# A change to a kernel

A Trainium2 kernel in raw Bass. Each change is traced through the code before it is run; then its result is given, and at the end why.

## The inputs

The reference program's inputs, by name, type and shape:

~~~text
L0_attn_u: float32 [8, 512, 128]
L0_attn_dt: float32 [64]
L0_attn_A: float32 [64]
L0_attn_Bmat: float32 [128, 64]
L0_attn_C: float32 [64, 128]
L0_attn_D: float32 [128]
L0_attn_norm_w: float32 [128]
L0_ffn_w_red: float32 [128, 16]
L0_ffn_wg: float32 [8, 16]
L0_ffn_W1: float32 [8, 128, 256]
L0_ffn_b1: float32 [8, 256]
L0_ffn_W2: float32 [8, 256, 128]
L0_ffn_b2: float32 [8, 128]
L0_c: float32 [8, 128]
L0_wmod: float32 [128, 768]
L1_attn_Wq: float32 [1024, 128]
L1_attn_Wk: float32 [1024, 128]
L1_attn_Wv: float32 [1024, 128]
L1_attn_Wlr: float32 [32, 128]
L1_attn_Wbeta: float32 [32, 128]
L1_attn_Wo: float32 [128, 1024]
L1_attn_W_in_init: float32 [1, 64, 16, 64]
L1_attn_W_out_init: float32 [1, 64, 16, 64]
L1_ffn_Wg: float32 [128, 8]
L1_ffn_W1: float32 [8, 128, 512]
L1_ffn_b1: float32 [8, 512]
L1_ffn_W2: float32 [8, 512, 128]
L1_ffn_b2: float32 [8, 128]
L1_c: float32 [8, 128]
L1_wmod: float32 [128, 768]
~~~

## The kernel

This version passes the check below. Parts that the changes do not touch are left out, as marked.

~~~python
from contextlib import ExitStack
import concourse.bass as bass
from concourse import mybir
ALU = mybir.AluOpType
ACT = mybir.ActivationFunctionType
AX_X = mybir.AxisListType.X
F32 = mybir.dt.float32
BF16 = mybir.dt.bfloat16
I32 = mybir.dt.int32
ds = bass.ds
P = 128
B, L, C = 8, 512, 128
BP = B // 2
CH = 64
NC = L // CH
T = BP * NC
W8 = NC * C
S = 64
E = 8
F0 = 256
F1 = 512
CAP = 256
H, D = 16, 64
HP = H // 2
HD = H * D
TILES0 = T + E
GRP = 4
ACT_TILES = 5
LN_ONCE = (0, 1, 2, 6)
LN_EPS, RMS_EPS = 1e-5, 1e-6
BASE_LR, BASE_WD = 0.001, 0.9
SA, CA, GA, SB, CB, GB = range(6)
class Chain:
    def __init__(self, eng, sem):
        self.eng, self.sem, self.base, self.k = eng, sem, 0, 0
    def link(self, ins):
        ins.then_inc(self.sem, 1)
        self.k += 1
        self.eng.wait_ge(self.sem, self.base + self.k)
    def enter(self, i, per):
        self.outer, self.per = self.base + self.k, per
        self.base, self.k = self.outer + i * per, 0
    def step(self):
        assert self.k == self.per, (self.k, self.per)
        self.base, self.k = self.outer, 0
    def leave(self, n):
        if self.k:
            self.step()
        self.base = self.outer + n * self.per
def program(nc, A):
    ctx = ExitStack()
    with ctx:
        def sb(name, shape, dt=F32):
            return ctx.enter_context(nc.sbuf_tensor(name, shape, dt))
        def sem(name):
            return ctx.enter_context(nc.semaphore(name))
        x_sb = sb("x_sb", [P, T * C])
        mod = [sb(f"mod{l}", [P, BP * 6 * C]) for l in range(2)]
        ident = sb("ident", [P, P])
        ones_f = sb("ones_f", [P, P])
        hT = sb("hT", [P, (T + 1) * P])
        w_qkv = sb("w_qkv", [P, 3 * HD])
        w_o = sb("w_o", [P, HP * C])
        small = sb("small", [P, 512])
        masks = sb("masks", [P, 4 * P], BF16)
        before, before_own, all_ones, own_ones = (masks[:, n * P:(n + 1) * P] for n in range(4))
        iota_b = sb("iota_b", [P, CAP], BF16)
        consts = sb("consts", [P, 128])
        iota_t, first_w, edges, tile_no = (consts[:, a:b] for a, b in ((0, 40), (40, 48), (56, 88), (88, 120)))
        part_no, batch_bit = consts[:, 120:121], consts[:, 121:122]
        arena = sb("arena", [P, 31744])
        def view(at, n, dt=F32):
            v = arena[:, at:at + n]
            return v if dt is F32 else v.bitcast(dt)
        sums, var, rstd = small[:, 0:T], small[:, 32:32 + T], small[:, 64:64 + T]
        ln_eps, rms_eps = small[:, 96:97], small[:, 97:98]
        dt2, a2, dts, decay = (small[:, 98 + n:99 + n] for n in range(4))
        dt_terms = small[:, 102:106]
        psum = ctx.enter_context(nc.psum_tensor("psum", [P, 4096], F32))
        ps = [psum[:, 1024 * i:1024 * (i + 1)] for i in (0, 2, 1, 3)]
        xc = view(0, T * C)
        sq = view(4096, T * C)
        stats = view(8192, 6 * T)
        spread = view(8384, 3 * T)
        yg = [view(8704 + 1024 * u, W8) for u in range(2)]
        states = [view(12800 + L * u, L) for u in range(2)]
        xs = [view(10752 + 1024 * u, W8) for u in range(2)]
        a_bc = view(15872, L)
        nb = view(16384, S)
        bmat = view(16448, S)
        normw = view(16512, 1)
        cmat = view(16576, C)
        d_row = view(13824, 4 * C)
        ct = view(17000, 16)
        cth = view(17016, 16)
        st = [view(17100 + 512 * l, 512) for l in range(2)]
        wm = [view(18200 + 768 * l, 768) for l in range(2)]
        w1a, w2a, b1a, b2a = view(12288, E * F0), view(14336, E * F0), view(16384, E * F0), view(18432, E * C)
        logits, shifted, e_exp, pick, onehot, cum, rank = (view(19456 + 256 * n, T * E) for n in range(7))
        onehot_b = view(21504, T * E // 2, BF16)
        n_cmp = view(21632, 320)
        tile_hot = view(21952, T * 40)
        w_gate, wg_n, wg_s, wg_t, wred_t = view(23232, E), view(23240, 16), view(23256, 16), view(23272, E), view(23280, C)
        r_hot = view(0, T * P // 2, BF16)
        t_rhs = view(2048, T * 80 // 2, BF16)
        gx = [view(4096 + 512 * u, GRP * C) for u in range(2)]
        xg = view(5120, GRP * C)
        hb = view(5632, GRP * F0)
        hgT = view(6656, GRP * F0)
        o_st = [view(7680 + 512 * u, GRP * C) for u in range(2)]
        back = [view(21504 + 1024 * u, W8) for u in range(2)]
        route = sb("route", [P, 1024])
        mx, m2, slot_f, tile_f, row_f, score, e_sum, n_tiles, t_end, t_start = (route[:, 32 * n:32 * n + 32] for n in range(10))
        wk, pos, e_of, keep = (route[:, 320 + 64 * n:384 + 64 * n] for n in range(4))
        id_f = route[:, 576:656]
        ids_i = route[:, 656:696].bitcast(I32)
        t_exp_i = route[:, 696:736].bitcast(I32)
        slot_i = route[:, 736:800].bitcast(I32)
        tile_i = route[:, 800:832].bitcast(I32)
        t_exp_f = route[:, 864:904]
        w1s = [view(12288 + 512 * u, F1) for u in range(2)]
        w2s = view(19840, E * F1)
        b1t, b2b = view(14336, E * 4), view(14400, E * C)
        wg1 = view(15424, E)
        lg1, sh1, pr1 = view(15488, 256), view(15744, 256), view(16000, 256)
        oh1 = view(16256, 512)
        ohb1 = view(16768, 256, BF16)
        run1 = view(17024, 512)
        rk1, scr1 = view(17536, 512), view(18048, 512)
        own_t, both_t, off1 = view(18560, 64), view(18624, 64), view(18688, 64)
        rhs1 = view(18752, 1024, BF16)
        numbers = view(17024, 512, BF16)
        cnt1 = view(19776, 16)
        pos_hot = view(0, T * P, BF16)
        gx1 = [view(4096 + 256 * u, 2 * C) for u in range(2)]
        xg1 = view(5120, 2 * C)
        hg1 = [view(5632 + 1024 * u, 4 * 2 * C) for u in range(2)]
        back1 = view(0, 2 * BP * W8)
        o1_st = [view(7680 + 256 * u, 2 * C) for u in range(2)]
        h_dram = [nc.dram_tensor(f"h_rows{f}", (B * L, C), F32, kind="Internal").ap() for f in range(2)]
        o_dram = nc.dram_tensor("o_rows", (TILES0 * P, C), F32, kind="Internal").ap()
        y_dram = nc.dram_tensor("y_rows", (P + 2 * B * L, C), F32, kind="Internal").ap()
        w_lb = view(14336, S)
        own_f, parity = view(12288, P), view(12416, P)
        tg = [view(16384 + 512 * u, 512) for u in range(2)]
        t_tok = view(17408, T * 2 * H)
        rate_sums = view(18432, 64)
        rate_diag = view(18496, 1024)
        rate_row, rate_pair, rate_half = small[:, 432:464], small[:, 464:480], small[:, 480:496]
        qk = [view(2048 * u, 2048) for u in range(2)]
        th = [view(4096 + 1024 * u, 1024) for u in range(2)]
        vT = [view(6144 + 1024 * u, 1024) for u in range(2)]
        v_tok = [view(8192 + 1024 * u, 1024) for u in range(2)]
        p_tok, k_tok, g_tok = view(10240, 1024), view(11264, 1024), view(12288, 1024)
        oT, w_outT = view(13312, 1024), view(14336, 1024)
        zs_at, eye_at = 15360, 23488
        zs = [view(zs_at + 2048 * u, 2048) for u in range(2)]
        wd, lr = view(19456, 1024), view(20480, 1024)
        eye = view(eye_at, D)
        w_in = [view(23552 + 2048 * bp, 1024) for bp in range(BP)]
        w_out = [view(24576 + 2048 * bp, 1024) for bp in range(BP)]
        y_gated = small[:, 128:256]
        z_max = small[:, 256:288]
        z_sum, z_rec = ([small[:, 288 + 64 * k + 32 * u:320 + 64 * k + 32 * u] for u in range(2)] for k in range(2))
        s_sum = small[:, 416:432]
        phase_end, passed = sem("phase_end"), sem("passed")
        x_in, c_in, wm_in, a0_in = sem("x_in"), sem("c_in"), sem("wm_in"), sem("a0_in")
        stats_done, difference_made = sem("stats_done"), sem("difference_made")
        consts_made, dve_step, pool_step = sem("consts_made"), sem("dve_step"), sem("pool_step")
        cond_tanh, cond_spread = sem("cond_tanh"), sem("cond_spread")
        mod_mm, mod_out = sem("mod_mm"), sem("mod_out")
        ln_var, ln_std, ln_rates, ln_normed, ln_scaled = (sem("ln_" + n) for n in ("var", "std", "rates", "normed", "scaled"))
        h_ready, h_turned, hT_ready = (sem(n) for n in ("h_ready", "h_turned", "hT_ready"))
        a0_exp, a0_par, a0_sq, a0_sum, a0_rms, a0_rec, a0_normed, a0_up, a0_scan, a0_spread, a0_y, a0_gated, a0_added = (
            sem("a0_" + n) for n in ("exp", "par", "sq", "sum", "rms", "rec", "normed", "up", "scan", "spread", "y", "gated", "added"))
        a1_w, wlb_in = sem("a1_w"), sem("wlb_in")
        rt_mm, rt_tanh, rt_sum, rt_spread, rt_wd, rt_lr, rt_tok, rt_tok_tanh = (
            sem("rt_" + n) for n in ("mm", "tanh", "sum", "spread", "wd", "lr", "tok", "tok_tanh"))
        pe_z, pe_a, pe_vt, pe_kt, pe_pv, pe_pq, pe_pk, pe_pt, pe_ow, pe_gout, pe_y, pe_gin = (
            sem("pe_" + n) for n in ("z", "a", "vt", "kt", "pv", "pq", "pk", "pt", "ow", "gout", "y", "gin"))
        w_set, eye_set = sem("w_set"), sem("eye_set")
        z_maxed, z_added, pa_done, s_done, am_done = (sem(n) for n in ("z_maxed", "z_added", "pa_done", "s_done", "am_done"))
        z_centered, z_summed, pk_norm, pq_norm, silu_q, silu_k, g_done, wout_new, y_scaled, win_new = (
            sem(n) for n in ("z_centered", "z_summed", "pk_norm", "pq_norm", "silu_q", "silu_k", "g_done", "wout_new", "y_scaled", "win_new"))
        z_exp, vT_out, tanh_q, tanh_k, vtok_out, ktok_out, ptok_out, oT_out, woutT_out = (
            sem(n) for n in ("z_exp", "vT_out", "tanh_q", "tanh_k", "vtok_out", "ktok_out", "ptok_out", "oT_out", "woutT_out"))
        v_scaled, k_scaled, wout_dec, win_dec, x_added = (sem(n) for n in ("v_scaled", "k_scaled", "wout_dec", "win_dec", "x_added"))
        h_stored = sem("h_stored")
        lg_mm, lg_out, ex_done, oh_done, cnt_done, rhs_ready, ids_mm, gw = (
            sem(n) for n in ("lg_mm", "lg_out", "ex_done", "oh_done", "cnt_done", "rhs_ready", "ids_mm", "gw"))
        f0_w, f1_b = sem("f0_w"), sem("f1_b")
        f1_w = [sem(f"f1_w{u}") for u in range(2)]
        y_zeroed, y_scattered, o1_free, y_sum, y_second, x_final = (
            sem(n) for n in ("y_zeroed", "y_scattered", "o1_free", "y_sum", "y_second", "x_final"))
        y_in = [sem(f"y_in{bp}") for bp in range(BP)]
        gathered = [sem(f"gathered{u}") for u in range(2)]
        x_turned, xg_ready, h_mm, hb_ready, hg_ready, hg_turned, hgT_ready, o_mm, o_ready = (
            sem("ex_" + n) for n in ("x_turned", "xg_ready", "h_mm", "hb_ready", "hg_ready", "hg_turned", "hgT_ready", "o_mm", "o_ready"))
        o_stored = [sem(f"o_stored{u}") for u in range(2)]
        back_in = [sem(f"back_in{u}") for u in range(2)]
        back_used, hot_made = sem("back_used"), sem("hot_made")
        out_sem = sem("out_sem")
        block = ctx.enter_context(nc.Block())
        def tiles(ap, i, n=NC):
            return ap[:, ds(i * (n * C), n * C)].rearrange("p (t c) -> p t c", c=C)
        def mod_of(l, bp, j):
            return mod[l][:, ds(bp * (6 * C) + j * C, C)]
        def over_tiles(ap, n=NC):
            return ap.unsqueeze(1).to_broadcast([P, n, C])
        def finish(eng, n):
            eng.drain().then_inc(phase_end, 1)
            eng.wait_ge(phase_end, 5 * n)
        def after(eng, sem, n):
            if n > 0:
                eng.wait_ge(sem, n)
        def tile_of(t):
            return t % BP * NC + t // BP
        def slot(r, j):
            return 4 * (j // 2) + 2 * r + j % 2
        def apart(eng):
            eng.sem_inc(passed, 1)
        def experts_of(eng, g):
            four = eng.value_load(t_exp_i[0:1, ds(g, 1)], min_val=0, max_val=E ** GRP - 1)
            return [((four >> (3 * t)) & (E - 1)).with_bounds(min_val=0, max_val=E - 1) for t in range(GRP)]
        @block.sync
        def _(sp):
            for b in range(B):
                bp, be = divmod(b, 2)
                sp.dma_start(x_sb[be * CH:(be + 1) * CH, bp * W8:(bp + 1) * W8].rearrange("p (t c) -> p t c", c=C),
                             A["L0_attn_u"][b].rearrange("(t p) c -> p t c", p=CH)).then_inc(x_in, 16)
            for l in range(2):
                sp.dma_start(ct[:, 8 * l:8 * l + 8], A[f"L{l}_cT"]).then_inc(c_in, 16)
                sp.dma_start(wm[l], A[f"L{l}_wmod"]).then_inc(wm_in, 16)
            col = lambda v: v.rearrange("(a b) -> a b", b=1)
            row = lambda v: v.rearrange("(a b) -> a b", a=1)
            for be in range(2):
                half = slice(be * S, be * S + S)
                sp.dma_start(dt2[half], col(A["L0_attn_dt"])).then_inc(a0_in, 16)
                sp.dma_start(a2[half], col(A["L0_attn_A"])).then_inc(a0_in, 16)
                sp.dma_start(cmat[half], A["L0_attn_C"]).then_inc(a0_in, 16)
            sp.dma_start(bmat, A["L0_attn_Bmat"]).then_inc(a0_in, 16)
            sp.dma_start(normw, col(A["L0_attn_norm_w"])).then_inc(a0_in, 16)
            sp.dma_start(d_row[0:1, :].rearrange("a (k c) -> a k c", c=C),
                         row(A["L0_attn_D"]).unsqueeze(1).to_broadcast([1, 4, C])).then_inc(a0_in, 16)
            sp.dma_start(wg_s[0:E, :], A["L0_ffn_wg"]).then_inc(gw, 16)
            sp.dma_start(wred_t[0:16, :], A["L0_ffn_w_redT"]).then_inc(gw, 16)
            for n, w in enumerate(("Wq", "Wk", "Wv")):
                sp.dma_start(w_qkv[:, n * HD:(n + 1) * HD], A[f"L1_attn_{w}T"]).then_inc(a1_w, 16)
            wo4 = A["L1_attn_WoT"].rearrange("(j e r d) c -> e r d j c", e=2, r=2, d=D)
            for q in range(2):
                for r in range(2):
                    sp.dma_start(w_o[r * D:(r + 1) * D, q * 512:(q + 1) * 512].rearrange("d (j c) -> d j c", c=C),
                                 wo4[q ^ r, r]).then_inc(a1_w, 16)
            finish(sp, 1)
            for bp in range(BP):
                for be in range(2):
                    half = slice(be * 512, be * 512 + 512)
                    for r in range(2):
                        sp.dma_start(w_in[bp][r * D:(r + 1) * D, half].rearrange("d (p c) -> d p c", c=D),
                                     A["W_inT"].rearrange("(p r) d c -> r d p c", r=2)[r]).then_inc(w_set, 16)
                        for g in range(2):
                            for q in range(2):
                                sp.dma_start(w_out[bp][q * D:(q + 1) * D, half].rearrange("d (g r j c) -> d g r j c", g=2, r=2, c=D)[:, g, r],
                                             A["W_out"].rearrange("(g j e r) d c -> g e r d j c", g=2, e=2, r=2)[g, q ^ r, r]
                                             ).then_inc(w_set, 16)
            finish(sp, 2)
            def store_h(f, k):
                with sp.Fori(0, BP) as bp:
                    sp.wait_ge(h_ready, bp + (4 * k + 1))
                    sp.dma_start(h_dram[f][ds(bp * (NC * P), NC * P), :].rearrange("(t p) c -> p t c", p=P),
                                 tiles(xc, bp)).then_inc(h_stored, 16)
            sp.dma_start(w1a.rearrange("c (e f) -> c e f", e=E), A["L0_ffn_W1"].rearrange("e c f -> c e f")).then_inc(f0_w, 16)
            sp.dma_start(w2a.rearrange("r (e j c) -> r e j c", e=E, j=2),
                         A["L0_ffn_W2"].rearrange("e (j r) c -> r e j c", r=P)).then_inc(f0_w, 16)
            sp.dma_start(b1a, A["L0_ffn_b1"].rearrange("(a e) f -> a (e f)", a=1).to_broadcast([P, E * F0])).then_inc(f0_w, 16)
            sp.dma_start(b2a, A["L0_ffn_b2"].rearrange("(a e) f -> a (e f)", a=1).to_broadcast([P, E * C])).then_inc(f0_w, 16)
            store_h(0, 1)
            finish(sp, 3)
            finish(sp, 4)
            with sp.Fori(0, TILES0 // GRP // 2) as i:
                for u in range(2):
                    g = i * 2 + u
                    sp.wait_ge(o_ready, g * GRP + GRP)
                    sp.dma_start(o_dram[ds(g * (GRP * P), GRP * P), :].rearrange("(t p) c -> p t c", p=P),
                                 o_st[u].rearrange("p (t c) -> p t c", c=C)).then_inc(o_stored[u], 16)
            for u in range(2):
                sp.wait_ge(o_stored[u], 16 * (TILES0 // GRP // 2) + 16)
            finish(sp, 5)
            sp.dma_start(w_lb[:, 0:32], A["L1_attn_WlrT"]).then_inc(wlb_in, 16)
            sp.dma_start(w_lb[:, 32:64], A["L1_attn_WbetaT"]).then_inc(wlb_in, 16)
            finish(sp, 6)
            for n in range(2 * BP):
                r0 = P + n * NC * P
                sp.dma_start(y_dram[r0:r0 + NC * P, :].rearrange("(t p) c -> p t c", p=P),
                             hT[:, T * P:(T + 1) * P].unsqueeze(1).to_broadcast([P, NC, C])).then_inc(y_zeroed, 16)
            finish(sp, 7)
            sp.dma_start(wg1, A["L1_ffn_Wg"]).then_inc(gw, 16)
            sp.dma_start(b1t, A["L1_b1_cols"]).then_inc(f1_b, 16)
            sp.dma_start(b2b, A["L1_ffn_b2"].rearrange("(a e) f -> a (e f)", a=1).to_broadcast([P, E * C])).then_inc(f1_b, 16)
            def expert_weights(e, u):
                sp.dma_start(w1s[u], A["L1_ffn_W1"].rearrange("e c f -> (e c) f")[ds(e * C, C), :]).then_inc(f1_w[u], 16)
            for u in range(2):
                expert_weights(u, u)
            store_h(1, 3)
            sp.dma_start(w2s.rearrange("r (e j c) -> r e j c", e=E, j=4),
                         A["L1_ffn_W2"].rearrange("e (j r) c -> r e j c", r=P)).then_inc(f1_b, 16)
            finish(sp, 8)
            with sp.Fori(1, E // 2) as i:
                for u in range(2):
                    e = i * 2 + u
                    sp.wait_ge(h_mm, e + (TILES0 - 1))
                    expert_weights(e, u)
            finish(sp, 9)
            for bp in range(BP):
                for k in range(2):
                    r0 = P + k * B * L + bp * NC * P
                    sp.dma_start(back1[:, (2 * bp + k) * W8:(2 * bp + k + 1) * W8].rearrange("p (t c) -> p t c", c=C),
                                 y_dram[r0:r0 + NC * P, :].rearrange("(t p) c -> p t c", p=P)).then_inc(y_in[bp], 16)
            for b in range(B):
                bp, be = divmod(b, 2)
                sp.wait_ge(x_final, bp + 1)
                sp.dma_start(A["out"][b].rearrange("(t p) c -> p t c", p=CH),
                             x_sb[be * CH:(be + 1) * CH, bp * W8:(bp + 1) * W8].rearrange("p (t c) -> p t c", c=C)
                             ).then_inc(out_sem, 16)
            finish(sp, 10)
            sp.wait_ge(out_sem, 16 * B)
        @block.gpsimd
        def _(pool):
            chain = Chain(pool, pool_step)
            chain.link(pool.memset(ident[:, :], 0.0))
            chain.link(pool.memset(ones_f[:, :], 1.0))
            chain.link(pool.memset(ln_eps, LN_EPS))
            chain.link(pool.memset(rms_eps, RMS_EPS))
            chain.link(pool.memset(hT[:, T * P:(T + 1) * P], 0.0))
            chain.link(pool.affine_select(out=ident[:, :], in_=ident[:, :], compare_op=ALU.not_equal, fill=1.0, base=0,
                               pattern=[[-1, P]], channel_multiplier=1))
            chain.link(pool.memset(masks[:, :], 1.0))
            chain.link(pool.memset(part_no, 0.0))
            chain.link(pool.affine_select(out=masks[:, 0:2 * P].rearrange("q (k p) -> q k p", k=2), in_=masks[:, 0:2 * P].rearrange("q (k p) -> q k p", k=2),
                               compare_op=ALU.is_gt, fill=0.0, base=0, pattern=[[0, 2], [1, P]], channel_multiplier=-1))
            chain.link(pool.memset(before_own[0:CH, CH:P], 0.0))
            chain.link(pool.memset(own_ones[0:CH, CH:P], 0.0))
            chain.link(pool.memset(own_ones[CH:P, 0:CH], 0.0))
            imprecise = dict(allow_small_or_imprecise_dtypes=True)
            chain.link(pool.iota(iota_b[:, :], pattern=[[1, CAP]], base=0, channel_multiplier=0, **imprecise))
            chain.link(pool.iota(iota_t, pattern=[[1, 40]], base=0, channel_multiplier=0, **imprecise))
            chain.link(pool.iota(first_w, pattern=[[-1, E]], base=E, channel_multiplier=0, **imprecise))
            chain.link(pool.iota(edges, pattern=[[P, T]], base=0, channel_multiplier=0, **imprecise))
            chain.link(pool.iota(tile_no, pattern=[[1, T]], base=0, channel_multiplier=0, **imprecise))
            chain.link(pool.iota(part_no, pattern=[[0, 1]], base=0, channel_multiplier=1, **imprecise))
            chain.link(pool.memset(rate_row, 0.0))
            chain.link(pool.affine_select(out=rate_row[0:32, :], in_=rate_row[0:32, :], compare_op=ALU.not_equal, fill=1.0, base=0,
                                          pattern=[[-1, 2 * H]], channel_multiplier=1))
            chain.link(pool.memset(batch_bit[0:CH], 0.0))
            chain.link(pool.memset(batch_bit[CH:P], 1.0))
            pool.sem_inc(consts_made, 1)
            for u in range(2):
                chain.link(pool.memset(xs[u], 0.0))
                pool.sem_inc(o_stored[u], 16)
            finish(pool, 1)
            def add_shift(l, k, j):
                with pool.Fori(0, BP) as bp:
                    pool.wait_ge(ln_scaled, bp + (4 * min(k, 2) + 1))
                    pool.tensor_tensor(tiles(xc, bp), tiles(xc, bp), over_tiles(mod_of(l, bp, j)), ALU.add).then_inc(h_ready, 1)
            add_shift(0, 0, SA)
            with pool.Fori(0, 2) as i:
                for u in range(2):
                    bp = i * 2 + u
                    pool.wait_ge(a0_gated, bp + 1)
                    pool.tensor_tensor(tiles(x_sb, bp), tiles(x_sb, bp), yg[u].rearrange("p (t c) -> p t c", c=C), ALU.add
                                       ).then_inc(a0_added, 1)
            finish(pool, 2)
            def rows_of(table, n):
                return bass.IndirectOffsetOnAxis(ap=table[:, n:n + 1], axis=0)
            def gather_back():
                for bp in range(BP):
                    u = bp % 2
                    pool.wait_ge(back_used, bp + 1)
                    apart(pool)
                    for t in range(NC):
                        pool.indirect_dma_start(back[u][:, t * C:(t + 1) * C], None, o_dram[:, :], rows_of(slot_i, bp * NC + t),
                                                bounds_check=TILES0 * P - 1, oob_is_err=False).then_inc(back_in[u], 16)
            add_shift(0, 1, SB)
            finish(pool, 3)
            finish(pool, 4)
            pool.wait_ge(h_stored, 64)
            for g in range(TILES0 // GRP):
                u = g % 2
                pool.wait_ge(x_turned, g + 1)
                apart(pool)
                for t in range(GRP):
                    pool.indirect_dma_start(gx[u][:, t * C:(t + 1) * C], None, h_dram[0][:, :], rows_of(ids_i, g * GRP + t),
                                            bounds_check=B * L - 1, oob_is_err=False).then_inc(gathered[u], 16)
            finish(pool, 5)
            gather_back()
            finish(pool, 6)
            pool.tensor_copy(eye[0:D, :], ident[0:D, 0:D])
            pool.tensor_copy(eye[D:P, :], ident[D:P, D:P]).then_inc(eye_set, 1)
            pool.wait_ge(w_set, 16 * 80)
            def decay(w, k, t, done):
                w4 = w[t % BP].rearrange("r (b p c) -> r b p c", b=2, c=D)
                d4 = wd[:, tile_of(t) * 32:tile_of(t) * 32 + 32].rearrange("r (b k p) -> r k b p", b=2, k=2)[:, k]
                pool.tensor_tensor(w4, w4, d4.unsqueeze(3).to_broadcast([P, 2, HP, D]), ALU.mult).then_inc(done, 1)
            def decay_out(t):
                pool.wait_ge(pe_ow, t + 1)
                after(pool, wout_new, t - 3)
                decay(w_out, 1, t, wout_dec)
            def decay_in(t):
                pool.wait_ge(pe_z, 2 * t + 2)
                after(pool, win_new, t - 3)
                decay(w_in, 0, t, win_dec)
            def rate(x, k, t, done):
                x3 = x.rearrange("r (h d) -> r h d", d=D)
                pool.tensor_tensor(x3, x3, lr[:, tile_of(t) * 32 + k * H:tile_of(t) * 32 + k * H + H].unsqueeze(2).to_broadcast([P, H, D]),
                                   ALU.mult).then_inc(done, 1)
            def scale_v(t):
                pool.wait_ge(vtok_out, t + 1)
                rate(v_tok[t % 2], 1, t, v_scaled)
            def scale_k(t):
                pool.wait_ge(ktok_out, t + 1)
                rate(k_tok, 0, t, k_scaled)
            def normalise_p(t, k, done):
                pool.wait_ge(z_summed, t + 1)
                z4 = zs[t % 2].rearrange("r (s k b n) -> r s k b n", s=8, k=2, b=2)[:, :, k]
                r3 = z_rec[t % 2].rearrange("r (s k b) -> r s k b", s=8, k=2)[:, :, k]
                pool.tensor_tensor(z4, z4, r3.unsqueeze(3).to_broadcast([P, 8, 2, CH]), ALU.mult).then_inc(done, 1)
            def make_g(t):
                pool.wait_ge(am_done, t + 1)
                pool.tensor_tensor(g_tok, g_tok, p_tok, ALU.mult).then_inc(g_done, 1)
            def add_y(t):
                pool.wait_ge(y_scaled, t + 1)
                x = x_sb[:, tile_of(t) * C:(tile_of(t) + 1) * C]
                pool.tensor_tensor(x, x, y_gated, ALU.add).then_inc(x_added, 1)
            for i in range(-1, T + 1):
                if 0 <= i - 1 < T:
                    add_y(i - 1)
                if 0 <= i < T:
                    decay_out(i)
                if 0 <= i < T:
                    scale_k(i)
                if 0 <= i + 1 < T:
                    normalise_p(i + 1, 0, pq_norm)
                if 0 <= i < T:
                    decay_in(i)
                if 0 <= i < T:
                    make_g(i)
                if 0 <= i + 1 < T:
                    normalise_p(i + 1, 1, pk_norm)
                if 0 <= i + 1 < T:
                    scale_v(i + 1)
            finish(pool, 7)
            add_shift(1, 3, SB)
            finish(pool, 8)
            pool.wait_ge(h_stored, 128)
            def fetch_rows(e):
                pool.wait_ge(x_turned, e + (TILES0 // GRP + 1))
                apart(pool)
                for t in range(2):
                    pool.indirect_dma_start(gx1[e % 2][:, t * C:(t + 1) * C], None, h_dram[1][:, :], rows_of(ids_i, e + E * t),
                                            bounds_check=B * L - 1, oob_is_err=False).then_inc(gathered[e % 2], 16)
            def scatter_rows(e, t):
                after(pool, y_scattered, e * 32 + t * 16)
                apart(pool)
                pool.indirect_dma_start(y_dram[:, :], rows_of(ids_i, e + (2 * E + E * t)), o1_st[e % 2][:, t * C:(t + 1) * C], None,
                                        bounds_check=P + 2 * B * L - 1, oob_is_err=False).then_inc(y_scattered, 16)
            for e in range(3):
                fetch_rows(e)
            pool.sem_inc(o1_free, 2)
            pool.wait_ge(y_zeroed, 32 * BP)
            for e in range(E):
                pool.wait_ge(o_ready, e + (TILES0 + 1))
                scatter_rows(e, 0)
                if e:
                    pool.sem_inc(o1_free, 1)
                if e + 3 < E:
                    fetch_rows(e + 3)
                scatter_rows(e, 1)
            pool.wait_ge(y_scattered, 32 * E)
            finish(pool, 9)
            with pool.Fori(0, BP) as bp:
                pool.wait_ge(y_sum, bp + 1)
                pool.tensor_tensor(tiles(x_sb, bp), tiles(x_sb, bp), tiles(back1, bp * 2), ALU.add).then_inc(x_final, 1)
            finish(pool, 10)
        @block.scalar
        def _(act):
            act.wait_ge(c_in, 32)
            act.activation(cth, ct, ACT.Tanh, scale=0.5).then_inc(cond_tanh, 1)
            def modulations_out(l):
                for bp in range(BP):
                    n = BP * l + bp
                    act.wait_ge(mod_mm, n + 1)
                    act.activation(mod[l][:, bp * 6 * C:(bp + 1) * 6 * C], ps[n % 4][:, 0:6 * C],
                                   ACT.Copy).then_inc(mod_out, 1)
            modulations_out(0)
            act.wait_ge(a0_in, 16 * 9)
            act.activation(dt_terms[:, 0:1], dt2, ACT.Exp, scale=-1.0).then_inc(a0_exp, 1)
            act.wait_ge(a0_par, 1)
            act.activation(decay, dt_terms[:, 3:4], ACT.Exp, scale=-1.0).then_inc(a0_exp, 1)
            modulations_out(1)
            finish(act, 1)
            def normalise(k):
                act.wait_ge(ln_var, LN_ONCE[k] + 1)
                act.activation(rstd, var, ACT.Sqrt, bias=ln_eps, scale=1.0 / C).then_inc(ln_std, 1)
                act.wait_ge(ln_rates, LN_ONCE[k] + 1)
                with act.Fori(0, BP) as bp:
                    for t in range(ACT_TILES):
                        last = act.activation(xc[:, ds(bp * W8 + t * C, C)], x_sb[:, ds(bp * W8 + t * C, C)], ACT.Identity,
                                              scale=rstd[:, ds(bp * NC + t, 1)], bias=sums[:, ds(bp * NC + t, 1)])
                    last.then_inc(ln_normed, 1)
            normalise(0)
            def square(bp):
                act.wait_ge(h_ready, bp + 1)
                act.activation(tiles(sq, bp), tiles(xc, bp), ACT.Square).then_inc(a0_sq, 1)
            def spread_states(bp):
                u = bp % 2
                act.wait_ge(a0_scan, bp + 1)
                if bp >= 2:
                    act.wait_ge(a0_y, bp - 1)
                for be in range(2):
                    half = slice(be * S, be * S + S)
                    last = act.activation(xs[u][half, :].rearrange("r (t e n) -> r t e n", e=2, n=CH)[:, :, be, :],
                                          states[u][half, :].rearrange("r (t n) -> r t n", n=CH), ACT.Copy)
                last.then_inc(a0_spread, 1)
            square(0)
            for bp in range(BP):
                act.wait_ge(a0_sum, bp + 1)
                act.activation(spread[:, bp * NC:(bp + 1) * NC], spread[:, bp * NC:(bp + 1) * NC], ACT.Sqrt, bias=rms_eps,
                               scale=1.0 / C).then_inc(a0_rms, 1)
                if bp + 1 < BP:
                    square(bp + 1)
                act.wait_ge(h_turned, bp + 1)
                act.activation(hT[:, bp * W8:(bp + 1) * W8].rearrange("c (e t n) -> c t e n", e=2, n=CH),
                               ps[bp % 2][:, :].rearrange("c (t e n) -> c t e n", e=2, n=CH), ACT.Copy).then_inc(hT_ready, 1)
                if bp:
                    spread_states(bp - 1)
            spread_states(BP - 1)
            finish(act, 2)
            def out_of_turn(k):
                with act.Fori(0, 2) as i:
                    for u in range(2):
                        bp = i * 2 + u
                        act.wait_ge(h_turned, bp + (4 * k + 1))
                        act.activation(hT[:, ds(bp * W8, W8)], ps[u][:, :], ACT.Copy).then_inc(hT_ready, 1)
            act.wait_ge(gw, 33)
            act.activation(wg_n[0:E, 0:1], wg_t[0:E, 0:1], ACT.Sqrt).then_inc(gw, 1)
            normalise(1)
            out_of_turn(1)
            finish(act, 3)
            act.wait_ge(oh_done, 1)
            act.activation(e_exp, shifted, ACT.Exp).then_inc(ex_done, 1)
            finish(act, 4)
            with act.Fori(0, TILES0 // GRP // 2) as i:
                for u in range(2):
                    act.wait_ge(hb_ready, i * (2 * GRP) + (u + 1) * GRP)
                    act.activation(hb, hb, ACT.Gelu).then_inc(hg_ready, 1)
            finish(act, 5)
            def rate_tanh(n):
                act.wait_ge(rt_mm, n + 1)
                if n >= 2:
                    act.wait_ge(rt_sum, n - 1)
                act.activation(tg[n % 2][0:32, :], ps[3][0:32, n % 2 * 512:(n % 2 + 1) * 512], ACT.Tanh, scale=0.5
                               ).then_inc(rt_tanh, 1)
            def turned_out(bp):
                act.wait_ge(h_turned, 2 * BP + bp + 1)
                act.activation(hT[:, bp * W8:(bp + 1) * W8], ps[bp % 2][:, :], ACT.Copy).then_inc(hT_ready, 1)
            def rates(bp):
                for n in (2 * bp, 2 * bp + 1):
                    rate_tanh(n)
                act.wait_ge(rt_tok, bp + 1)
                act.activation(t_tok[:, bp * 256:(bp + 1) * 256], ps[2][:, bp % 2 * 512:bp % 2 * 512 + 256], ACT.Tanh, scale=0.5
                               ).then_inc(rt_tok_tanh, 1)
            for bp in range(BP):
                act.wait_ge(ln_var, LN_ONCE[2] + bp + 1)
                now = slice(bp * NC, (bp + 1) * NC)
                act.activation(rstd[:, now], var[:, now], ACT.Sqrt, bias=ln_eps, scale=1.0 / C).then_inc(ln_std, 1)
                if bp:
                    turned_out(bp - 1)
                act.wait_ge(ln_rates, LN_ONCE[2] + bp + 1)
                for t in range(bp * NC, (bp + 1) * NC):
                    last = act.activation(xc[:, t * C:(t + 1) * C], x_sb[:, t * C:(t + 1) * C], ACT.Identity,
                                          scale=rstd[:, t:t + 1], bias=sums[:, t:t + 1])
                last.then_inc(ln_normed, 1)
                if bp:
                    rates(bp - 1)
            turned_out(BP - 1)
            rates(BP - 1)
            finish(act, 6)
            def v_out(t):
                act.wait_ge(pe_pv, t + 1)
                after(act, pe_a, t - 1)
                act.activation(vT[t % 2], ps[0], ACT.Copy).then_inc(vT_out, 1)
            def v_tok_out(t):
                act.wait_ge(pe_vt, t + 1)
                after(act, pe_gout, t - 1)
                act.activation(v_tok[t % 2], ps[1], ACT.Copy).then_inc(vtok_out, 1)
            def q_tanh(t):
                act.wait_ge(pe_pq, t + 1)
                after(act, silu_q, t)
                act.activation(th[0], ps[1], ACT.Tanh, scale=0.5).then_inc(tanh_q, 1)
            def k_tanh(t):
                act.wait_ge(pe_pk, t + 1)
                after(act, silu_k, t)
                act.activation(th[1], ps[3], ACT.Tanh, scale=0.5).then_inc(tanh_k, 1)
            def exponentials(t, jh):
                z = zs[t % 2][:, jh * 1024:(jh + 1) * 1024]
                act.wait_ge(z_centered, 2 * t + jh + 1)
                act.activation(z, z, ACT.Exp, scale=0.5).then_inc(z_exp, 1)
            def p_tok_out(t):
                act.wait_ge(pe_pt, t + 1)
                after(act, g_done, t)
                after(act, pe_gout, t)
                act.activation(p_tok, ps[3], ACT.Copy).then_inc(ptok_out, 1)
            def k_tok_out(t):
                act.wait_ge(pe_kt, t + 1)
                after(act, pe_gin, t)
                act.activation(k_tok, ps[2], ACT.Copy).then_inc(ktok_out, 1)
            def of_states(k):
                return psum[:, 0:2048].rearrange("r (g k c) -> r k g c", k=2, c=D)[:, k]
            def w_outT_out(t):
                act.wait_ge(pe_ow, t + 1)
                after(act, pe_a, t)
                act.activation(w_outT.rearrange("r (g c) -> r g c", c=D), of_states(1), ACT.Copy).then_inc(woutT_out, 1)
            def oT_of(t):
                act.wait_ge(pe_ow, t + 1)
                after(act, pe_y, t)
                act.activation(oT.rearrange("r (g c) -> r g c", c=D), of_states(0), ACT.Copy).then_inc(oT_out, 1)
# ... lines 627 to 664 left out
            for bp in range(BP):
                act.wait_ge(y_in[bp], 32)
                for t in range(NC):
                    at = (2 * bp + 1) * W8 + t * C
                    last = act.activation(back1[:, at:at + C], back1[:, at:at + C], ACT.Copy,
                                          scale=wk[:, T + bp * NC + t:T + bp * NC + t + 1])
                last.then_inc(y_second, 1)
            finish(act, 10)
        @block.vector
        def _(dve):
# ... lines 675 to 681 left out
            def statistics():
                with dve.Fori(0, BP) as bp:
                    for t in range(NC):
                        last = dve.bn_stats(stats[:, ds(bp * (NC * 6) + t * 6, 6)], x_sb[:, ds(bp * W8 + t * C, C)])
                    last.then_inc(stats_done, 1)
# ... lines 687 to 711 left out
            def rate_sum(n):
                dve.wait_ge(rt_tanh, n + 1)
                dve.tensor_reduce(rate_sums[0:32, n * 8:(n + 1) * 8], tg[n % 2][0:32, :].rearrange("r (g n) -> r g n", n=CH),
                                  AX_X, ALU.add).then_inc(rt_sum, 1)
# ... lines 716 to 745 left out
            def sum_squares(bp):
                dve.wait_ge(a0_sq, bp + 1)
                dve.tensor_reduce(spread[:, bp * NC:(bp + 1) * NC], tiles(sq, bp), AX_X, ALU.add).then_inc(a0_sum, 1)
            def rms_norm(bp):
                rec = spread[:, bp * NC:(bp + 1) * NC]
                dve.wait_ge(a0_rms, bp + 1)
                dve.reciprocal(rec, rec).then_inc(a0_rec, 1)
                dve.wait_ge(a0_rec, bp + 1)
                dve.tensor_tensor(tiles(xc, bp), tiles(xc, bp), rec.unsqueeze(2).to_broadcast([P, NC, C]), ALU.mult
                                  ).then_inc(a0_normed, 1)
            def scan(bp):
                u = bp % 2
                dve.wait_ge(a0_up, bp + 1)
                if bp >= 2:
                    dve.wait_ge(a0_spread, bp - 1)
                dve.tensor_tensor_scan(states[u], a_bc, ps[2][:, u * L:(u + 1) * L], 0.0, ALU.mult, ALU.add).then_inc(a0_scan, 1)
            def gate(bp):
                u = bp % 2
                dve.wait_ge(a0_y, bp + 1)
                if bp >= 2:
                    dve.wait_ge(a0_added, bp - 1)
                dve.tensor_tensor(yg[u].rearrange("p (t c) -> p t c", c=C), ps[3][:, :].rearrange("p (t c) -> p t c", c=C),
                                  over_tiles(mod_of(0, bp, GA)), ALU.mult).then_inc(a0_gated, 1)
# ... lines 769 to 779 left out
            def logits_out(f, dst):
                dve.wait_ge(lg_mm, f + 1)
                dve.tensor_copy(dst, ps[2][:, 0:T * E]).then_inc(lg_out, 1)
# ... lines 783 to 854 left out
            def add_bias1(g):
                of = experts_of(dve, g)
                for t, e in enumerate(of):
                    dve.wait_ge(h_mm, g * GRP + (t // 2 * 2 + 2))
                    dve.tensor_tensor(hb[:, t * F0:(t + 1) * F0], ps[1][:, t * F0:(t + 1) * F0], b1a[:, ds(e * F0, F0)],
                                      ALU.add).then_inc(hb_ready, 1)
            def turned_out(g):
                dve.wait_ge(hg_turned, g + 1)
                dve.tensor_copy(hgT, ps[2][:, :]).then_inc(hgT_ready, 1)
            def add_bias2(g, u, n):
                of = experts_of(dve, g)
                dve.wait_ge(o_stored[u], n * 16 + 16)
                dve.wait_ge(o_mm, g * GRP + GRP)
                for t, e in enumerate(of):
                    dve.tensor_tensor(o_st[u][:, t * C:(t + 1) * C], ps[3][:, t * C:(t + 1) * C], b2a[:, ds(e * C, C)],
                                      ALU.add).then_inc(o_ready, 1)
            def rows_out(g):
                dve.wait_ge(x_turned, g + 3)
                dve.tensor_copy(xg, ps[0][:, 0:GRP * C]).then_inc(xg_ready, 1)
# ... lines 874 to 903 left out
            def scale_and_shift(bp):
                dve.wait_ge(ln_normed, 2 * BP + bp + 1)
                chain.link(dve.tensor_tensor(tiles(xc, bp), tiles(xc, bp), over_tiles(mod_of(1, bp, CA)), ALU.mult))
                dve.tensor_tensor(tiles(xc, bp), tiles(xc, bp), over_tiles(mod_of(1, bp, SA)), ALU.add).then_inc(h_ready, 1)
# ... lines 908 to 940 left out
            def q_silu(t):
                dve.wait_ge(tanh_q, t + 1)
                after(dve, pe_z, 2 * t - 2)
                dve.scalar_tensor_tensor(qk[t % 2][:, 0:1024], th[0], 1.0, ps[1], ALU.add, ALU.mult).then_inc(silu_q, 1)
            def k_silu(t):
                dve.wait_ge(tanh_k, t + 1)
                after(dve, pe_z, 2 * t - 2)
                after(dve, pe_kt, t - 1)
                dve.scalar_tensor_tensor(qk[t % 2][:, 1024:2048], th[1], 1.0, ps[3], ALU.add, ALU.mult).then_inc(silu_k, 1)
            def maxima(t, jh):
                dve.wait_ge(pe_z, 2 * t + jh + 1)
                dve.tensor_reduce(z_max[:, 16 * jh:16 * jh + 16], h3(ps[2 + jh]), AX_X, ALU.max).then_inc(z_maxed, 1)
            def centre(t, jh):
                dve.wait_ge(z_maxed, 2 * t + jh + 1)
                after(dve, pe_pt, t - 1)
                after(dve, pe_ow, t - 1)
                dve.tensor_tensor(h3(zs[t % 2][:, jh * 1024:(jh + 1) * 1024]), h3(ps[2 + jh]),
                                  z_max[:, 16 * jh:16 * jh + 16].unsqueeze(2).to_broadcast([P, 16, CH]), ALU.subtract).then_inc(z_centered, 1)
            def add_up(t, jh):
                dve.wait_ge(z_exp, 2 * t + jh + 1)
                dve.tensor_reduce(z_sum[t % 2][:, 16 * jh:16 * jh + 16], h3(zs[t % 2][:, jh * 1024:(jh + 1) * 1024]), AX_X, ALU.add
                                  ).then_inc(z_added, 1)
            def invert(t):
                dve.wait_ge(z_added, 2 * t + 2)
                after(dve, pk_norm, t - 1)
                after(dve, pq_norm, t - 1)
                dve.reciprocal(z_rec[t % 2], z_sum[t % 2]).then_inc(z_summed, 1)
            def weigh(t):
                dve.wait_ge(pe_a, t + 1)
                dve.wait_ge(ptok_out, t + 1)
                after(dve, pe_gin, t)
                dve.tensor_tensor(g_tok, p_tok, ps[0], ALU.mult).then_inc(pa_done, 1)
            def mean(t):
                dve.wait_ge(pa_done, t + 1)
                dve.tensor_reduce(s_sum, h3(g_tok), AX_X, ALU.add).then_inc(s_done, 1)
            def difference(t):
                dve.wait_ge(s_done, t + 1)
                dve.tensor_tensor(h3(g_tok), h3(ps[0]), s_sum.unsqueeze(2).to_broadcast([P, H, D]), ALU.subtract).then_inc(am_done, 1)
            def update_out(t):
                dve.wait_ge(pe_gout, t + 1)
                dve.wait_ge(wout_dec, t + 1)
                dve.tensor_tensor(w_out[t % BP], w_out[t % BP], ps[1], ALU.add).then_inc(wout_new, 1)
            def update_in(t):
                dve.wait_ge(pe_gin, t + 1)
                dve.wait_ge(win_dec, t + 1)
                dve.tensor_tensor(w_in[t % BP], w_in[t % BP], ps[0], ALU.add).then_inc(win_new, 1)
            def gate_y(t):
                dve.wait_ge(pe_y, t + 1)
                after(dve, x_added, t)
                dve.tensor_tensor(y_gated, ps[1][:, 0:C], mod_of(1, t % BP, GA), ALU.mult).then_inc(y_scaled, 1)
# ... lines 991 to 1102 left out
            def slot_rows_out(e):
                dve.wait_ge(x_turned, e + (TILES0 // GRP + 3))
                dve.tensor_copy(xg1, ps[0][:, 0:2 * C]).then_inc(xg_ready, 1)
            def results_out(e, u):
                dve.wait_ge(o1_free, e + 1)
                dve.wait_ge(o_mm, e + (TILES0 + 1))
                dve.tensor_tensor(o1_st[u].rearrange("p (t c) -> p t c", c=C),
                                  ps[3][:, u * 512:u * 512 + 2 * C].rearrange("p (t c) -> p t c", c=C),
                                  over_tiles(b2b[:, ds(e * C, C)], 2), ALU.add).then_inc(o_ready, 1)
# ... lines 1112 to 1121 left out
            for bp in range(BP):
                dve.wait_ge(y_in[bp], 32)
                b3 = [back1[:, (2 * bp + k) * W8:(2 * bp + k + 1) * W8].rearrange("p (t c) -> p t c", c=C) for k in range(2)]
                chain.link(dve.tensor_tensor(b3[0], b3[0], wk[:, bp * NC:(bp + 1) * NC].unsqueeze(2).to_broadcast([P, NC, C]),
                                             ALU.mult))
                dve.wait_ge(y_second, bp + 1)
                chain.link(dve.tensor_tensor(b3[0], b3[0], b3[1], ALU.add))
                dve.tensor_tensor(b3[0], b3[0], over_tiles(mod[1][:, (bp * 6 + GB) * C:(bp * 6 + GB + 1) * C]), ALU.mult
                                  ).then_inc(y_sum, 1)
            finish(dve, 10)
        @block.tensor
        def _(pe):
# ... lines 1134 to 1146 left out
            def turn(bp, k):
                pe.wait_ge(h_ready, 4 * k + bp + 1)
                if bp >= 2:
                    pe.wait_ge(hT_ready, 4 * k + bp - 1)
                for t in range(NC):
                    mm = pe.transpose(ps[bp % 2][:, t * P:(t + 1) * P], xc[:, bp * W8 + t * C:bp * W8 + (t + 1) * C], ident[:, :])
                mm.then_inc(h_turned, 1)
            def read_states(bp):
                if bp:
                    pe.wait_ge(a0_gated, bp)
                for n in range(2):
                    pe.matmul(ps[3][:, n * 4 * C:(n + 1) * 4 * C], ones_f[0:1, 0:P], d_row[0:1, :], start=True, stop=False)
                pe.wait_ge(a0_spread, bp + 1)
                for t in range(NC):
                    mm = pe.matmul(ps[3][:, t * C:(t + 1) * C], xs[bp % 2][:, t * P:(t + 1) * P], cmat, start=False,
                                   stop=(t % 4 == 3))
                mm.then_inc(a0_y, 1)
# ... lines 1164 to 1207 left out
            def turn_x(g, u, n):
                pe.wait_ge(gathered[u], n * (16 * GRP) + 16 * GRP)
                for t in range(GRP):
                    mm = pe.transpose(ps[0][:, t * P:(t + 1) * P], gx[u][:, t * C:(t + 1) * C], ident[:, :])
                mm.then_inc(x_turned, 1)
            def first_product(g):
                of = experts_of(pe, g)
                pe.wait_ge(xg_ready, g + 1)
                for t, e in enumerate(of):
                    pe.matmul(ps[1][:, t * F0:(t + 1) * F0], xg[:, t * P:(t + 1) * P], w1a[:, ds(e * F0, F0)],
                              start=True, stop=True).then_inc(h_mm, 1)
            def turn_hidden(g):
                pe.wait_ge(hg_ready, g + 1)
                for t in range(2 * GRP):
                    mm = pe.transpose(ps[2][:, t * P:(t + 1) * P], hb[:, t * P:(t + 1) * P], ident[:, :])
                mm.then_inc(hg_turned, 1)
# ... lines 1224 to 1272 left out
            def project(t, j, bank, done):
                at = tile_of(t) * P
                for p in range(HP):
                    mm = pe.matmul(ps[bank][:, p * P:(p + 1) * P], w_qkv[:, j * HD + p * P:j * HD + (p + 1) * P], hT[:, at:at + P],
                                   start=True, stop=True)
                mm.then_inc(done, 1)
            def half(q):
                return slice(q * D, q * D + D)
            def col(*at):
                n = 0
                for k, size in at:
                    n = n * size + k
                return slice(n * D, n * D + D)
            def heads(js):
                for j in js:
                    for e in range(2):
                        for be in range(2):
                            for r in range(2):
                                yield j, e, be, r, r ^ e, 2 * j + e, slot(r, j)
            def pairs(js):
                for j in js:
                    for be in range(2):
                        for e in range(2):
                            for r in range(2):
                                yield j, e, be, r, r ^ e, 2 * j + e, slot(r, j)
            def states_q(t):
                for j, e, be, r, q, p, s in pairs(range(4)):
                    at = zs_at + 2048 * (t % 2) + s * 256 + be * D
                    o_and_eye = arena[half(q), at:2 * eye_at - at].rearrange("r (k x) -> r k x", k=2)[:, :, 0:D]
                    mm = pe.matmul(ps[2 * q][half(r), (j * 2 + be) * P:(j * 2 + be + 1) * P].rearrange("r (k n) -> r k n", k=2),
                                   w_out[t % BP][half(q), col((be, 2), (s, 8))], o_and_eye, start=True, stop=True)
                mm.then_inc(pe_ow, 1)
            def y_of(t):
                pe.wait_ge(oT_out, t + 1)
                for n in range(HP):
                    mm = pe.matmul(ps[1][:, 0:C], oT[:, n * P:(n + 1) * P], w_o[:, n * C:(n + 1) * C], start=(n == 0), stop=(n == HP - 1))
                mm.then_inc(pe_y, 1)
# ... lines 1310 to 1323 left out
            def k_turn(t):
                pe.wait_ge(silu_k, t + 1)
                for p in range(HP):
                    mm = pe.transpose(ps[2][:, p * P:(p + 1) * P], qk[t % 2][:, 1024 + p * P:1024 + (p + 1) * P], ident[:, :])
                mm.then_inc(pe_kt, 1)
# ... lines 1329 to 1335 left out
            def v_turn(t):
                pe.wait_ge(vT_out, t + 1)
                for p in range(HP):
                    mm = pe.transpose(ps[1][:, p * P:(p + 1) * P], vT[t % 2][:, p * P:(p + 1) * P], ident[:, :])
                mm.then_inc(pe_vt, 1)
# ... lines 1341 to 1439 left out
            def turn_slots(e, u, n):
                pe.wait_ge(gathered[u], n * 32 + (16 * TILES0 // 2 + 32))
                for t in range(2):
                    mm = pe.transpose(ps[0][:, t * P:(t + 1) * P], gx1[u][:, t * C:(t + 1) * C], ident[:, :])
                mm.then_inc(x_turned, 1)
            def slots_first(e, u, n):
                pe.wait_ge(f1_w[u], n * 16 + 16)
                pe.wait_ge(xg_ready, e + (g0 + 1))
                for j in range(4):
                    mm = pe.matmul(ps[1 + u][:, j * 256:(j + 1) * 256], w1s[u][:, j * P:(j + 1) * P], xg1, start=True, stop=True)
                mm.then_inc(h_mm, 1)
# ... lines 1451 to 1472 left out
INS = ["L0_attn_u", "L0_attn_dt", "L0_attn_A", "L0_attn_Bmat", "L0_attn_C", "L0_attn_D", "L0_attn_norm_w",
# ... lines 1474 to 1488 left out
def kernel(**inputs):
    import numpy as np
    import concourse.bacc as bacc
    from concourse.bass_utils import run_bass_kernel_spmd
    nc = bacc.Bacc("TRN2", target_bir_lowering=False, num_devices=1)
    arrays = layouts(inputs)
    A = {n: nc.dram_tensor(f"in_{n}", a.shape, mybir.dt.from_np(a.dtype), kind="ExternalInput").ap()
         for n, a in arrays.items()}
    A["out"] = nc.dram_tensor("out_x", (B, L, C), F32, kind="ExternalOutput").ap()
# ... lines 1498 to 1501 left out
~~~

## The check

Each version is built for the chip and then run in the instruction-level simulator with its race detector on. The run must end, and the outputs must be finite and agree with the reference within bounds. A version can fail by a data race, a semaphore race, a deadlock, NaN or inf, wrong values, a read of memory that it has not written, or a refusal by the build. The simulator fills memory that was never written with NaN and refuses most reads of bytes that still belong to an earlier tile.

## Change 1, to the kernel above

~~~diff
--- before.py
+++ after.py
@@ -190,8 +190,9 @@
             sem(n) for n in ("lg_mm", "lg_out", "ex_done", "oh_done", "cnt_done", "rhs_ready", "ids_mm", "gw"))
         f0_w, f1_b = sem("f0_w"), sem("f1_b")
         f1_w = [sem(f"f1_w{u}") for u in range(2)]
-        y_zeroed, y_scattered, o1_free, y_sum, y_second, x_final = (
-            sem(n) for n in ("y_zeroed", "y_scattered", "o1_free", "y_sum", "y_second", "x_final"))
+        y_zeroed, o1_free, y_sum, y_second, x_final = (
+            sem(n) for n in ("y_zeroed", "o1_free", "y_sum", "y_second", "x_final"))
+        y_scattered = [sem(f"y_scattered{u}") for u in range(2)]
         y_in = [sem(f"y_in{bp}") for bp in range(BP)]
         gathered = [sem(f"gathered{u}") for u in range(2)]
         x_turned, xg_ready, h_mm, hb_ready, hg_ready, hg_turned, hgT_ready, o_mm, o_ready = (
@@ -459,23 +460,24 @@
                     pool.indirect_dma_start(gx1[e % 2][:, t * C:(t + 1) * C], None, h_dram[1][:, :], rows_of(ids_i, e + E * t),
                                             bounds_check=B * L - 1, oob_is_err=False).then_inc(gathered[e % 2], 16)
             def scatter_rows(e, t):
-                after(pool, y_scattered, e * 32 + t * 16)
-                apart(pool)
                 pool.indirect_dma_start(y_dram[:, :], rows_of(ids_i, e + (2 * E + E * t)), o1_st[e % 2][:, t * C:(t + 1) * C], None,
-                                        bounds_check=P + 2 * B * L - 1, oob_is_err=False).then_inc(y_scattered, 16)
+                                        bounds_check=P + 2 * B * L - 1, oob_is_err=False).then_inc(y_scattered[e % 2], 16)
             for e in range(3):
                 fetch_rows(e)
             pool.sem_inc(o1_free, 2)
             pool.wait_ge(y_zeroed, 32 * BP)
             for e in range(E):
                 pool.wait_ge(o_ready, e + (TILES0 + 1))
+                apart(pool)
                 scatter_rows(e, 0)
+                scatter_rows(e, 1)
                 if e:
+                    pool.wait_ge(y_scattered[(e - 1) % 2], (e + 1) // 2 * 32)
                     pool.sem_inc(o1_free, 1)
                 if e + 3 < E:
                     fetch_rows(e + 3)
-                scatter_rows(e, 1)
-            pool.wait_ge(y_scattered, 32 * E)
+            for u in range(2):
+                pool.wait_ge(y_scattered[u], 16 * E)
             finish(pool, 9)
             with pool.Fori(0, BP) as bp:
                 pool.wait_ge(y_sum, bp + 1)
~~~

### Trace

1. The diff, in order.
 - Semaphore hunk: the scalar `y_scattered` leaves the tuple and becomes a list of two, `y_scattered[0]` and `y_scattered[1]`.
 - `scatter_rows`: drops `after(pool, y_scattered, e * 32 + t * 16)` and `apart(pool)`; the increment of 16 goes to `y_scattered[e % 2]`.
 - Expert loop: one `apart(pool)`, both scatters back to back, then for e > 0 a wait on the previous expert's parity before `o1_free`.
 - End: two waits for `16 * E` replace one for `32 * E`.
 Buffers: `o1_st[0..1]`, `y_dram` (8320 rows), `ids_i`.

2. Do the new thresholds count correctly? Each expert adds 32 to its parity. At e=1 the wait is `y_scattered[0] >= 32`, met only by expert 0's two DMAs. At e=2 it is `[1] >= 32`, at e=4 `[1] >= 64` (experts 1 and 3), at e=7 `[0] >= 128` (experts 0, 2, 4, 6). The end waits for 128 on each, which is four experts times 32. The counts agree.

3. Can a later DMA fill an earlier count? At e=4 the wait on `[1]` for 64 comes after experts 1 and 3 and before expert 5 is issued. Nothing beyond 64 can be outstanding on that semaphore. Both DMAs must finish to reach it, so no partial count is mistaken for completion.

4. Is `o1_st` overwritten too early? `results_out(e, u)` waits `o1_free >= e + 1`. Pool gives 2 at first and one per e >= 1. Expert 2 needs 3, which comes after `y_scattered[0] >= 32`, so both reads of `o1_st[0]` are over. Expert 7 needs 8, given at e=6 after expert 5's 96 on `[1]`. Closed by the new wait before `pool.sem_inc(o1_free, 1)`.

5. Is there a cycle? At e=1 Pool waits on `o_ready` for expert 1, whose `results_out` needs `o1_free >= 2`, already given. Pool then waits only for scatters already issued. `fetch_rows(4)` waits `x_turned >= 15`; `turn_slots` increments that count once per expert, through printed waits on gathers issued earlier. No new cycle appears; parts of the PE loop are left out.

6. Is the source ready and are indices legal? `o_ready >= e + 41` still precedes both scatters, and `results_out` writes both 128-column halves in one instruction. The index columns `e + 16` and `e + 24` are unchanged. Nothing new is read unwritten.

7. What orders two scatters now? Before, `(0,1)` waited for 16, `(1,0)` for 32, `(1,1)` for 48: every scatter began after all earlier ones had landed. Now `(0,0)` and `(0,1)` have no instruction between them. At e=1, `(1,0)` and `(1,1)` are issued before `y_scattered[0] >= 32`. `o_ready` for expert 1 does not imply that expert 0's scatter finished, since `o1_free` starts at 2. Four scatters can be in flight.

8. Does the common queue order them? The Trainium skill's DMA page says that a later descriptor on the same engine may finish its write before an earlier one, and that nothing orders DMAs across the 16 engines; only the completion semaphore does. So the writes are unordered.

9. Do these writes share memory? All name `y_dram[:, :]` as destination, with rows chosen at run time. Rows from 128 on hold (choice, token) results, and distinct slots should name distinct rows. `P + 2 * B * L` has 128 extra rows: `y_zeroed` and the reads into `back1` both start at row `P`, so rows 0 to 127 look like a place for empty slots. Two scatters with empty slots could name one such row. The code that forms the indices is left out, and with 8192 choices against 8 * 256 slots most slots are likely full, so real row overlap is not established.

10. Could the values still be right? Overlap in rows 0 to 127 would not reach the output, because no printed DMA reads them. Wrong values are thus unlikely. A detector that takes the declared destination sees whole-tensor writes with no order; one that takes resolved rows reports only shared rows. The skill does not say which.

11. Weighing: counts, staging reuse, sources and progress close. The open place is the `y_dram` write pair, first met at `scatter_rows(0, 0)` followed by `scatter_rows(0, 1)`, then across experts 0 and 1. The removed wait was their only order. The forecast is a data race on `y_dram`, with a pass possible if the detector resolves rows and all are distinct.

Verdict before the run: it fails with a data race (chance of passing: 35 in 100).

### Result

The version passed the check. It also gave the right result on a Trainium2 chip.

## Why change 1 passed

A near version failed with a semaphore race:

~~~text
SemaphoreRace: Pool (I-1380) waits for semaphore $203 y_scattered >= 32, which can be met by Pool (I-1359) (incremented it to 16), Pool (I-1362) (incremented it to 32) and also by Pool (I-1375) (incremented it to 48), Pool (I-1378) (incremented it to 64): on hardware the wait may pass after either.
~~~

From that version to this one:

~~~diff
--- before.py
+++ after.py
@@ -191,6 +191,7 @@
         f0_w, f1_b = sem("f0_w"), sem("f1_b")
         f1_w = [sem(f"f1_w{u}") for u in range(2)]
-        y_zeroed, y_scattered, o1_free, y_sum, y_second, x_final = (
-            sem(n) for n in ("y_zeroed", "y_scattered", "o1_free", "y_sum", "y_second", "x_final"))
+        y_zeroed, o1_free, y_sum, y_second, x_final = (
+            sem(n) for n in ("y_zeroed", "o1_free", "y_sum", "y_second", "x_final"))
+        y_scattered = [sem(f"y_scattered{u}") for u in range(2)]
         y_in = [sem(f"y_in{bp}") for bp in range(BP)]
         gathered = [sem(f"gathered{u}") for u in range(2)]
@@ -461,5 +462,5 @@
             def scatter_rows(e, t):
                 pool.indirect_dma_start(y_dram[:, :], rows_of(ids_i, e + (2 * E + E * t)), o1_st[e % 2][:, t * C:(t + 1) * C], None,
-                                        bounds_check=P + 2 * B * L - 1, oob_is_err=False).then_inc(y_scattered, 16)
+                                        bounds_check=P + 2 * B * L - 1, oob_is_err=False).then_inc(y_scattered[e % 2], 16)
             for e in range(3):
                 fetch_rows(e)
@@ -472,9 +473,10 @@
                 scatter_rows(e, 1)
                 if e:
-                    pool.wait_ge(y_scattered, e * 32)
+                    pool.wait_ge(y_scattered[(e - 1) % 2], (e + 1) // 2 * 32)
                     pool.sem_inc(o1_free, 1)
                 if e + 3 < E:
                     fetch_rows(e + 3)
-            pool.wait_ge(y_scattered, 32 * E)
+            for u in range(2):
+                pool.wait_ge(y_scattered[u], 16 * E)
             finish(pool, 9)
             with pool.Fori(0, BP) as bp:
~~~

The easiest place to break was the wait that now lets two experts' scatters be in flight together. In the near version one `y_scattered` took every increment. At expert 1 Pool waited for 32 after issuing expert 1's own two scatters, so four DMAs could supply the count: the message names increments to 16, 32, 48 and 64. A passed wait would not show that expert 0's reads of `o1_st[0]` were over, yet `o1_free` was raised on it.

Here `then_inc(y_scattered[e % 2], 16)` splits the counts. The wait `y_scattered[(e - 1) % 2], (e + 1) // 2 * 32` at e=1 asks 32 of parity 0, which only expert 0's two DMAs can give. At e=4 it asks 64 of parity 1: experts 1 and 3, with expert 5 not yet issued. This is the DMA page's rule of one semaphore per in-flight slot, and it removes the second way to meet the count that the message reports.

The writes to `y_dram` of one expert's two scatters, and of two neighbouring experts' scatters, have no order among themselves; expert e + 2's scatters are issued only after the wait for expert e. The detector accepted that. Likely their rows are distinct; the index code is left out. `pool.wait_ge(y_scattered[u], 16 * E)` closes all of them before `finish(pool, 9)` and the reads into `back1`.

The trace in hindsight. Step 11 went wrong: "The forecast is a data race on `y_dram`". Steps 7 and 8 correctly found the scatters unordered, but an unordered pair of these scatters is a fault only if the two touch the same bytes. Step 9 itself said "real row overlap is not established", and step 10 that a clash in rows 0 to 127 would not reach the output. Step 11 still ranked the removed wait as decisive, assuming that the detector would charge the whole declared `y_dram[:, :]`.

In the printed code results start at row `P`, every `back1` load starts at `r0 = P + ...`, and the end waits for 128 on each parity cover all eight experts. Which accesses the detector compares is not shown by any printed line.

Steps 2 to 4 recount correctly: 32, 64 and 128, and 96 on parity 1 at e=6. Step 3 closed the near version's actual fault. Step 9's "8192 choices" is right for two choices of 4096 tokens, but "most slots are likely full" was a guess.

To carry over. When a change lets two slots' DMAs be in flight, give each slot its own completion semaphore and check that every awaited count can come only from DMAs already meant. Before calling unordered indirect scatters a race, establish that they share rows.
